# A change to a kernel

A Trainium2 kernel in Tile for eight cores. Each change is traced through the code before it is run; then its result is given, and at the end why.

## The inputs

From the reference program:

~~~python
kernel_name = 'mk_sandwich_d1_jaxref_r8_a1e629'
~~~

The reference program's inputs, by name, type and shape, before any split over the cores:

~~~text
L0_attn_x: bfloat16 [4, 256, 256]
L0_attn_Wq: bfloat16 [256, 256]
L0_attn_Wk: bfloat16 [256, 256]
L0_attn_Wv: bfloat16 [256, 256]
L0_attn_Wo: bfloat16 [256, 256]
L0_ffn_ln1_w: bfloat16 [256]
L0_ffn_ln2_w: bfloat16 [256]
L0_ffn_Wq: bfloat16 [256, 4096]
L0_ffn_Wk: bfloat16 [256, 512]
L0_ffn_Wv: bfloat16 [256, 512]
L0_ffn_Wo: bfloat16 [4096, 256]
L0_ffn_Wr: bfloat16 [256, 32]
L0_ffn_expert_bias: bfloat16 [32]
L0_ffn_Wg: bfloat16 [32, 256, 128]
L0_ffn_Wu: bfloat16 [32, 256, 128]
L0_ffn_Wd: bfloat16 [32, 128, 256]
L0_ffn_Wsg: bfloat16 [256, 128]
L0_ffn_Wsu: bfloat16 [256, 128]
L0_ffn_Wsd: bfloat16 [128, 256]
~~~

## The kernel

This version passes the check below.

~~~python
import math
import numpy as np
import concourse.bass as bass
from concourse import mybir
F32 = mybir.dt.float32
F16 = mybir.dt.float16
BF = mybir.dt.bfloat16
I32 = mybir.dt.int32
AF = mybir.ActivationFunctionType
ALU = mybir.AluOpType
AX = mybir.AxisListType
PE, ACT, DVE, POOL = (getattr(mybir.EngineType, n) for n in ("PE", "Activation", "DVE", "Pool"))
EPS = 1e-5
SHIFTB = 22.0
CAPB = 105.0
CLIP = 3.75
LNS = 2.0**-28
BIG = 1e4
SCA = 0.25
SCB = 1.0 / math.sqrt(128.0)
NEG = 1e30
def input_shard_spec():
    return {"L0_attn_x": (("core_a", "core_b"), None, None)}
def _tables():
    i = np.arange(128)
    tok = np.stack([2 * i, 2 * i + 1])
    keys = np.arange(256)
    inv = 1.0 / 10000.0 ** (np.arange(0, 128, 2, dtype=np.float64) / 128)
    ang = inv[:, None] * tok.reshape(-1)[None, :]
    cos, sin = np.cos(ang), np.sin(ang)
    kang = inv[:, None] * keys[None, :]
    kcos, ksin = np.cos(kang), np.sin(kang)
    rope = [
        np.concatenate([cos, cos]),
        np.concatenate([sin, sin]),
        np.concatenate([kcos, kcos]),
        np.concatenate([-ksin, ksin]),
        np.concatenate([ksin, ksin]),
        np.concatenate([kcos, -kcos]),
    ]
    qa, qb = tok[:, :64], tok[:, 64:]
    ka, kb = keys[:128], keys[128:]
    ma = (ka[:, None, None] <= qa[None]).astype(np.float64).reshape(128, 128)
    mb = (kb[:, None, None] <= qb[None]).astype(np.float64).reshape(128, 128)
    cen = np.eye(256) - 1.0 / 256
    cen = cen.reshape(2, 128, 256).transpose(1, 0, 2).reshape(128, 512)
    seen = np.stack([ma, np.ones_like(ma), mb], axis=1).reshape(128, 384) > 0
    first = np.concatenate([ma, mb, cen, np.where(seen, CAPB / SCB, -BIG)], axis=1).astype(np.float16)
    return first, np.concatenate(rope, axis=1).astype(np.float16)
def kernel(tc, ins, outs):
    nc = tc.nc
    V, S, G, T = nc.vector, nc.scalar, nc.gpsimd, nc.tensor
    out = outs[0]
    first_np, rope_np = _tables()
    first_d = nc.inline_tensor(first_np, "tabfirst")
    rope_d = nc.inline_tensor(rope_np, "tabrope")
    r = V.partition_id() % 2
    with (
        tc.sbuf_pool(name="w", bufs=1) as W,
        tc.sbuf_pool(name="tmp", bufs=2) as TMP,
        tc.manual_schedule(engines={PE, ACT, DVE, POOL}),
    ):
        S.preload_act_table_set("natural_log_exp_and_others")
        cache = {}
        def tl(name, shape, dt, tag=None):
            if name not in cache:
                kw = {"tag": tag} if tag else {}
                cache[name] = W.tile(shape, dt, name=name, **kw)
            return cache[name]
        x = tl("x", [128, 2, 256], BF)
        nc.sync.dma_start(out=x[:].rearrange("p t d -> p (t d)"), in_=ins["L0_attn_x"][0].rearrange("(i t) d -> i (t d)", t=2))
        wa = {}
        for n, eng in (("Wq", nc.scalar), ("Wk", nc.sync), ("Wv", nc.scalar), ("Wo", nc.sync)):
            wa[n] = tl("a" + n, [128, 2, 256], BF)
            eng.dma_start(out=wa[n][:], in_=ins["L0_attn_" + n].rearrange("(c p) i -> p c i", p=128))
        first = tl("first", [128, 1152], F16)
        nc.sync.dma_start(out=first[:], in_=first_d[:, :])
        maskA = first[:, 0:256]
        limitB = first[:, 768:1152].rearrange("p (a q) -> p a q", a=3)
        center = first[:, 256:768].rearrange("p (c n) -> p c n", c=2)
        wk = tl("wk", [128, 2, 512], BF)
        wks = tl("wks", [128, 2, 512], BF)
        wv = tl("wv", [128, 2, 512], BF)
        nc.sync.dma_start(out=wk[:], in_=ins["L0_ffn_Wk"].rearrange("(c p) n -> p c n", p=128))
        rope = tl("rope", [128, 1536], F16)
        nc.sync.dma_start(out=rope[:], in_=rope_d[:, :])
        cosq, sinq = rope[:, 0:256], rope[:, 256:512]
        ktab = rope[:, 512:1536].rearrange("p (a n) -> p a n", a=2)
        nc.sync.dma_start(out=wv[:], in_=ins["L0_ffn_Wv"].rearrange("(c p) n -> p c n", p=128))
        wq = tl("wq", [128, 2, 4096], BF)
        for i in range(4):
            nc.sync.dma_start(out=wq[:, :, i * 1024 : (i + 1) * 1024], in_=ins["L0_ffn_Wq"][:, i * 1024 : (i + 1) * 1024].rearrange("(c p) n -> p c n", p=128))
        wo = tl("wo", [128, 32, 256], BF)
        for i in range(4):
            nc.sync.dma_start(out=wo[:, i * 8 : (i + 1) * 8, :], in_=ins["L0_ffn_Wo"][i * 1024 : (i + 1) * 1024, :].rearrange("(h p) n -> p h n", p=128))
        wsg = tl("wsg", [128, 2, 128], BF)
        wsu = tl("wsu", [128, 2, 128], BF)
        wsd = tl("wsd", [128, 256], BF)
        nc.sync.dma_start(out=wsg[:], in_=ins["L0_ffn_Wsg"].rearrange("(p c) n -> p c n", c=2))
        nc.sync.dma_start(out=wsu[:], in_=ins["L0_ffn_Wsu"].rearrange("(p c) n -> p c n", c=2))
        wg, wu, wd = [], [], []
        for i in range(4):
            g_ = tl(f"wg{i}", [128, 8, 2, 128], BF)
            u_ = tl(f"wu{i}", [128, 8, 2, 128], BF)
            d_ = tl(f"wd{i}", [128, 8, 256], BF)
            nc.sync.dma_start(out=g_[:].rearrange("p e c i -> p e (c i)"), in_=ins["L0_ffn_Wg"][i * 8 : i * 8 + 8].rearrange("e (p c) i -> p e (c i)", c=2))
            nc.sync.dma_start(out=u_[:].rearrange("p e c i -> p e (c i)"), in_=ins["L0_ffn_Wu"][i * 8 : i * 8 + 8].rearrange("e (p c) i -> p e (c i)", c=2))
            if i == 0:
                nc.sync.dma_start(out=wsd[:], in_=ins["L0_ffn_Wsd"][:, :])
            nc.sync.dma_start(out=d_[:], in_=ins["L0_ffn_Wd"][i * 8 : i * 8 + 8].rearrange("e p n -> p e n"))
            wg.append(g_)
            wu.append(u_)
            wd.append(d_)
        wz = tl("wz", [128, 512], BF)
        V.memset(wz[:], 0.0)
        identb = tl("identb", [128, 128], BF)
        ident = tl("ident", [128, 128], F16)
        ones = tl("ones", [128, 128], BF)
        cst = tl("cst", [128, 8], F32)
        G.memset(identb[:], 1.0)
        G.affine_select(out=identb[:], in_=identb[:], pattern=[[1, 128]], base=0, channel_multiplier=-1, compare_op=ALU.is_equal, fill=0.0)
        G.tensor_copy(out=ident[:], in_=identb[:])
        identf = tl("identf", [128, 128], F32)
        for i, v in enumerate((EPS, -SHIFTB, math.log(LNS), EPS * EPS, 1e-30)):
            G.memset(cst[:, i : i + 1], v)
        eps_c, shift_c, lns_c, eps2_c, tiny_c = (cst[:, i : i + 1] for i in range(5))
        wT = {}
        for n in ("Wq", "Wk"):
            wT[n] = tl("T" + n, [128, 2, 16, 32], BF)
            G.memset(wT[n][:], 0.0)
        wop = tl("wop", [128, 2, 16, 32], BF)
        VA = tl("VA", [128, 2, 16, 32], F16)
        G.memset(wop[:], 0.0)
        G.tensor_copy(out=wop[:, :, :, 0:16], in_=wa["Wo"][:].rearrange("p o (h d) -> p o h d", d=16))
        G.memset(VA[:], 0.0)
        G.memset(ones[:], 1.0)
        ln1 = tl("ln1", [128, 2], BF)
        ln2 = tl("ln2", [128, 2], BF)
        ebias = tl("ebias", [128, 32], BF)
        wr = tl("wr", [128, 2, 32], BF)
        G.dma_start(out=ln1[:], in_=ins["L0_ffn_ln1_w"].rearrange("(c p) -> p c", p=128), allow_slow_non_contiguous=True)
        G.dma_start(out=ln2[:], in_=ins["L0_ffn_ln2_w"].rearrange("(p c) -> p c", c=2))
        G.dma_start(out=ebias[:], in_=ins["L0_ffn_expert_bias"][:].partition_broadcast(128))
        G.dma_start(out=wr[:], in_=ins["L0_ffn_Wr"].rearrange("(p c) n -> p c n", c=2))
        wks_v = wks[:].rearrange("p c (k s d) -> p (c k) s d", k=4, s=2)
        wk_v = wk[:].rearrange("p c (k s d) -> p (c k) s d", k=4, s=2)
        for s in range(2):
            G.tensor_copy(out=wks_v[:, :, s, :], in_=wk_v[:, :, 1 - s, :])
        ln1f = tl("ln1f", [128, 2], F32)
        ln2f = tl("ln2f", [128, 2], F32)
        ebf = tl("ebf", [128, 32], F32)
        cos_o = tl("cos_o", [128, 128], F16)
        sin_o = tl("sin_o", [128, 128], F16)
        limit_o = tl("limit_o", [128, 3, 64], F16)
        def own_tables():
            for dst, src in ((cos_o, cosq), (sin_o, sinq)):
                V.tensor_copy(out=dst[:].rearrange("p (o n) -> p o n", o=1), in_=src.rearrange("p (t n) -> p t n", t=2)[:, bass.ds(r, 1), :])
            V.tensor_copy(out=limit_o[:].rearrange("p a (o n) -> p a o n", o=1), in_=limitB.rearrange("p a (t n) -> p a t n", t=2)[:, :, bass.ds(r, 1), :])
        acc = tl("acc", [128, 2], F32)
        rB = tl("rB", [128, 32], F32)
        def rsqrt(dst, src, n, bias=eps_c, scale=1.0):
            lnv = TMP.tile([128, 2], F32, name="lnv")
            S.activation(lnv[:, 0:n], src, AF.Ln, bias=bias, scale=scale)
            S.activation(dst, lnv[:, 0:n], AF.Exp, scale=-0.5)
        def stats(src, mv):
            st = TMP.tile([128, 6], F32, name="bnst")
            V.bn_stats(out=st[:], in_=src)
            V.bn_aggr(out=mv, in_=st[:])
        onef = tl("onef", [128, 1], F32)
        G.memset(onef[:], 1.0)
        ok = tl("ok", [128, 6], F32)
        clip = tl("clip", [128, 512], F16)
        def clipped(c):
            qk = cache["QK"][:, c].rearrange("p a q -> p (a q)")
            sq = tl("clipq", [128, 512], F16)
            G.tensor_tensor(out=sq[:], in0=qk, in1=qk, op=ALU.mult)
            G.tensor_tensor(out=sq[:] if c else clip[:], in0=sq[:], in1=sq[:], op=ALU.mult)
            if c:
                G.tensor_tensor(out=clip[:], in0=clip[:], in1=sq[:], op=ALU.add)
        def in_range(part):
            okr = tl("okr", [128, 32], F32)
            if part == 0:
                V.tensor_reduce(ok[:, 4:5], clip[:], axis=AX.X, op=ALU.max)
            elif part == 1:
                V.tensor_scalar(ok[:, 4:5], ok[:, 4:5], CLIP**4 - 2.0, None, ALU.is_lt)
                V.tensor_scalar(okr[:], rB[:], math.exp(SHIFTB - CAPB + 1), None, ALU.is_gt)
                V.tensor_reduce(ok[:, 1:2], acc[:, 0:2], axis=AX.X, op=ALU.add)
            else:
                V.scalar_tensor_tensor(okr[:], rB[:], 1e36, okr[:], ALU.is_lt, ALU.mult, accum_out=ok[:, 0:1])
                V.scalar_tensor_tensor(ok[:, 3:4], ok[:, 1:2], 100.0, ok[:, 4:5], ALU.is_lt, ALU.mult)
                V.scalar_tensor_tensor(ok[:, 3:4], ok[:, 0:1], 32.0, ok[:, 3:4], ALU.is_ge, ALU.mult)
        def rows_in_range(PB):
            oki = tl("oki", [1, 1], I32)
            pk = PB.tile([1, 1], F32, name="pk", tag="b")
            T.matmul(pk[:], ok[:, 3:4], onef[:], start=True, stop=True)
            V.tensor_copy(out=oki[:], in_=pk[:])
            return oki
        def attention(safe, PO):
            scores_pool = tc.psum_pool(name="ps", bufs=2)
            PS = scores_pool.__enter__()
            def bank():
                return PO.tile([128, 512], F32, name="o", tag="o")
            def warm(n):
                ps = bank()
                for _ in range(n):
                    T.matmul(ps[:], wz[:, 0:128], wz[:], start=True, stop=True)
            dia = tl("dia", [128, 2, 128], F16)
            def diagonal(t, scale):
                V.tensor_scalar(dia[:, t, :], ident[:], scale, None, ALU.mult)
            def transposes(src, dst, evac):
                pt = [PO.tile([128, 256], F32, name="pt", tag="o") for _ in range(2)]
                for c in range(2):
                    for t in range(2):
                        T.matmul(pt[c][:].rearrange("p (i t) -> p t i", t=2)[:, t], src[:, t, c * 128 : c * 128 + 128], dia[:, t, :], start=True, stop=True)
                for c in range(2):
                    evac(c, dst[:, c, :], pt[c][:])
            def weight(n):
                pt = PO.tile([128, 2, 2, 128], BF, name="ptw", tag="o")
                for ic in range(2):
                    for oc in range(2):
                        T.transpose(pt[:, ic, oc, :], wa[n][:, oc, ic * 128 : ic * 128 + 128], identb[:])
                if n == "Wv":
                    wT[n] = tl("T" + n, [128, 2, 256], BF)
                    V.tensor_copy(out=wT[n][:], in_=pt[:].rearrange("p i o q -> p i (o q)"))
                else:
                    S.mul(wT[n][:, :, :, 0:16], pt[:].rearrange("p i o (h d) -> p i (o h) d", d=16), 0.5 if n == "Wq" else 2.0)
            mv = tl("mv0", [128, 2, 2], F32)
            rs = tl("rs0", [128, 2], F32)
            for t in range(2):
                stats(x[:, t, :], mv[:, t, :])
            rsqrt(rs[:], mv[:, :, 1], 2)
            h = tl("h", [128, 2, 256], F16)
            for t in range(2):
                V.tensor_scalar(h[:, t, :], x[:, t, :], mv[:, t, 0:1], None, ALU.subtract)
            if not safe:
                warm(5)
                weight("Wq")
                weight("Wk")
                warm(2)
            for t in range(2):
                diagonal(t, rs[:, t : t + 1])
            hT = tl("hT", [128, 2, 256], F16)
            transposes(h, hT, lambda c, o, i: (V.tensor_copy if c else S.copy)(out=o, in_=i))
            if not safe:
                weight("Wv")
            QK = tl("QK", [128, 4, 2, 256], F16)
            def qk(c):
                ps = bank()
                for i, n in enumerate(("Wq", "Wk")):
                    for ic in range(2):
                        rhs = hT[:, ic, :].rearrange("p (s f t) -> p s t f", s=2, t=2) if i == 0 else hT[:, ic, :]
                        T.matmul(ps[:, i * 256 : i * 256 + 256], wT[n][:, ic, 4 * c : 4 * c + 4, :].rearrange("p h d -> p (h d)"), rhs, start=ic == 0, stop=ic == 1)
                dst = QK[:, c].rearrange("p a q -> p (a q)")
                if safe:
                    S.copy(out=dst, in_=ps[:])
                else:
                    V.tensor_scalar(dst, ps[:], CLIP, -CLIP, ALU.min, ALU.max)
            def valuesA():
                pv = bank()
                for k in range(2):
                    for ic in range(2):
                        T.matmul(pv[:, k * 256 : k * 256 + 256], hT[:, ic, k * 128 : k * 128 + 128], wT["Wv"][:, ic, :], start=ic == 0, stop=ic == 1)
                V.tensor_copy(out=VA[:, :, :, 0:16], in_=pv[:].rearrange("p (k h d) -> p k h d", k=2, d=16))
            PA = tl("big", [128, 6144], F16)[:].bitcast(BF).rearrange("p (h q) -> p h q", h=16)
            if safe:
                bT = tl("bT", [128, 256], BF)
                V.tensor_scalar(bT[:], maskA, 0.5, -NEG, ALU.is_lt, ALU.mult)
                bQ = tl("bQ", [128, 2, 128], BF)
                pt = PO.tile([128, 2, 128], BF, name="ptb", tag="o")
                for s in range(2):
                    T.transpose(pt[:, s, :], bT[:, s * 128 : s * 128 + 128], identb[:])
                V.tensor_copy(out=bQ[:], in_=pt[:])
                nmx = tl("nmx", [128, 4], F32)
                nmb = tl("nmb", [128, 4], BF)
                dg = tl("dg", [128, 4, 128], BF)
            def neg_max(ps, col):
                V.tensor_reduce(nmx[:, col : col + 1], ps, axis=AX.X, op=ALU.max, negate=True)
                V.tensor_copy(out=nmb[:, col : col + 1], in_=nmx[:, col : col + 1])
                V.tensor_scalar(nmx[:, col : col + 1], nmb[:, col : col + 1], 1.0, None, ALU.mult)
                V.tensor_scalar(dg[:, col, :], identb[:], nmx[:, col : col + 1], None, ALU.mult)
            sA_ = {}
            def scoresA(hp):
                c, j0 = hp // 2, 2 * (hp % 2)
                ps = PS.tile([128, 2, 512], F32, name="s", tag="s")
                for i in range(2):
                    rows = slice(32 * (j0 + i), 32 * (j0 + i) + 16)
                    q, k = QK[rows, c, 0, :], QK[rows, c, 1, :]
                    if safe:
                        for s in range(2):
                            pm = bank()
                            T.matmul(pm[:, 0 : 128 * (s + 1)], q[:, s * 128 : s * 128 + 128], k[:, 0 : 128 * (s + 1)], start=True, stop=False, skip_group_check=True)
                            T.matmul(pm[:, s * 128 : s * 128 + 128], identb[:], bQ[:, s, :], start=False, stop=True, skip_group_check=True)
                            neg_max(pm[:, 0 : 128 * (s + 1)], 2 * i + s)
                    T.matmul(ps[:, i, 0:256], k[:, 0:128], q, start=True, stop=not safe, skip_group_check=True)
                    T.matmul(ps[:, i, 256:384], k[:, 128:256], q[:, 128:256], start=not safe, stop=not safe, skip_group_check=True)
                    if safe:
                        for s in range(2):
                            T.matmul(ps[:, i, s * 128 : s * 128 + 128], ones[:], dg[:, 2 * i + s, :], start=False, stop=False, skip_group_check=True)
                        T.matmul(ps[:, i, 256:384], ones[:], dg[:, 2 * i + 1, :], start=False, stop=False, skip_group_check=True)
                        T.matmul(ps[:, i, 0:128], identb[:], bT[:, 0:128], start=False, stop=False, skip_group_check=True)
                        T.matmul(ps[:, i, 256:384], identb[:], bT[:, 128:256], start=False, stop=True, skip_group_check=True)
                pa = PA[:, 2 * hp : 2 * hp + 2, :]
                sA_[hp] = (pa, ps)
            def expA(hp):
                pa, ps = sA_.pop(hp)
                S.activation(pa, ps[:, :, 0:384], AF.Exp, scale=SCA)
                if not safe:
                    diag = pa.rearrange("p h (a q) -> p h a q", a=3)[:, :, 0:3:2, :]
                    V.tensor_tensor(out=diag, in0=diag, in1=maskA.rearrange("p (a q) -> p a q", a=2).unsqueeze(1).to_broadcast([128, 2, 2, 128]), op=ALU.mult)
            oA, sA = [], []
            def avA(c):
                if c % 2 == 0:
                    oA.append(bank())
                    sA.append(PO.tile([128, 512], F32, name="sA", tag="pw", bufs=1) if c else bank())
                for dst, ls in ((sA[-1], None), (oA[-1], VA)):
                    o = dst[:, (c % 2) * 256 : (c % 2) * 256 + 256]
                    for k in range(2):
                        for j in range(4):
                            hd = 4 * c + j
                            lhs = ones[:, 0:32] if ls is None else VA[:, k, hd, :]
                            rows = slice(32 * j, 32 * j + 32)
                            if k == 0:
                                T.matmul(o[rows, :], lhs, PA[:, hd, 0:256], start=True, stop=False, skip_group_check=True)
                            else:
                                T.matmul(o[rows, 128:256], lhs, PA[:, hd, 256:384], start=False, stop=True, skip_group_check=True)
            OAT = tl("OAT", [128, 4, 256], F16)
            def normA(half):
                ln = TMP.tile([128, 512], F32, name="lnS", tag="f0")
                rb = TMP.tile([128, 512], F32, name="rb", tag="f1")
                S.activation(ln[:], sA[half][:], AF.Ln, bias=tiny_c, scale=LNS)
                S.activation(rb[:], ln[:], AF.Exp, scale=-1.0, bias=lns_c, accum_out=acc[:, half : half + 1])
                for i in range(2):
                    V.tensor_tensor(
                        out=OAT[:, 2 * half + i, :].rearrange("p (t s f) -> p s t f", t=2, s=2),
                        in0=oA[half][:, i * 256 : i * 256 + 256].rearrange("p (s t f) -> p s t f", t=2, s=2),
                        in1=rb[:, i * 256 : i * 256 + 256].rearrange("p (s t f) -> p s t f", t=2, s=2),
                        op=ALU.mult,
                    )
            def project_weight(c2):
                wT["Wo"] = tl("TWo", [128, 4, 256], F16)
                pw = PO.tile([128, 512], F32, name="pwo", tag="pw", bufs=1)
                for i in range(2):
                    c = 2 * c2 + i
                    for oc in range(2):
                        T.matmul(pw[:, i * 256 : i * 256 + 256], wop[:, oc, 4 * c : 4 * c + 4, :].rearrange("p h d -> p (h d)"), center[:, oc, :], start=oc == 0, stop=oc == 1)
                V.tensor_copy(out=wT["Wo"][:, 2 * c2 : 2 * c2 + 2, :].rearrange("p c n -> p (c n)"), in_=pw[:])
            qk(0)
            qk(1)
            xc = tl("xc", [128, 2, 256], F32)
            for t in range(2):
                V.tensor_scalar(xc[:, t, :], x[:, t, :], mv[:, t, 0:1], None, ALU.subtract)
            scoresA(0)
            scoresA(1)
            qk(2)
            expA(0)
            scoresA(2)
            qk(3)
            expA(1)
            scoresA(3)
            valuesA()
            if not safe:
                G.tensor_copy(out=identf[:], in_=identb[:])
                for c in range(3):
                    clipped(c)
                G.tensor_copy(out=ln1f[:], in_=ln1[:])
                G.tensor_copy(out=ln2f[:], in_=ln2[:])
                G.tensor_copy(out=ebf[:], in_=ebias[:])
                clipped(3)
            for hp in range(2, 8):
                expA(hp)
                if hp + 2 < 8:
                    scoresA(hp + 2)
                if not safe and hp in (2, 4):
                    project_weight(hp // 4)
                if hp % 2 == 1:
                    avA(hp // 2 - 1)
            if not safe:
                own_tables()
            normA(0)
            avA(3)
            normA(1)
            wo_ps = [bank(), bank()]
            for c2 in range(2):
                for t in range(2):
                    for c in (2 * c2, 2 * c2 + 1):
                        T.matmul(wo_ps[t][:, 0:256], OAT[:, c, t * 128 : t * 128 + 128], wT["Wo"][:, c, :], start=c == 0, stop=c == 3)
            if not safe:
                warm(9)
            sw1 = tl("sw1", [128, 4], F32)
            rs1 = tl("rs1", [128, 2], F32)
            ss1 = tl("ss1", [128, 4], F32)
            rs2 = tl("rs2", [128, 2], F32)
            xc1 = tl("xc1", [128, 2, 256], F16)
            def mean_square(t, src, dst):
                if t:
                    stats(src, dst[:, 1:3])
                else:
                    sq = TMP.tile([128, 256], F32, name="sqx", tag="f1")
                    S.activation(sq[:], src, AF.Square, scale=1.0 / 16, accum_out=dst[:, 0:1])
            for t in range(2):
                mean_square(t, wo_ps[t][:, 0:256], sw1)
            for t in range(2):
                rsqrt(rs1[:, t : t + 1], sw1[:, 2 * t : 2 * t + 1], 1)
                V.scalar_tensor_tensor(xc1[:, t, :], wo_ps[t][:, 0:256], rs1[:, t : t + 1], xc[:, t, :], ALU.mult, ALU.add)
            for t in range(2):
                mean_square(t, xc1[:, t, :], ss1)
            for t in range(2):
                rsqrt(rs2[:, t : t + 1], ss1[:, 2 * t : 2 * t + 1], 1, bias=eps2_c, scale=1.0 + EPS)
                diagonal(t, rs2[:, t : t + 1])
            hbT = tl("hbT", [128, 2, 256], F16)
            def evac_ln1(c, o, i):
                if c:
                    V.tensor_scalar(o, i, ln1f[:, c : c + 1], None, ALU.mult)
                else:
                    S.activation(o, i, AF.Copy, scale=ln1f[:, c : c + 1])
            transposes(xc1, hbT, evac_ln1)
            hbo = tl("hbo", [128, 2, 128], F16)
            V.tensor_copy(out=hbo[:].unsqueeze(3), in_=hbT[:].rearrange("p c (i t) -> p c i t", t=2)[:, :, :, bass.ds(r, 1)])
            def residuals():
                mo = tl("mo", [128, 1], F32)
                so = tl("so", [128, 1], F32)
                xco = tl("xco", [128, 256], F16)
                x1o = tl("x1o", [128, 256], F32)
                hso = tl("hso", [128, 256], F32)
                rso = tl("rso", [128, 1], F32)
                V.tensor_copy(out=mo[:], in_=mv[:, bass.ds(r, 1), 0])
                V.tensor_copy(out=so[:], in_=ss1[:].rearrange("p (t k) -> p t k", k=2)[:, bass.ds(r, 1), 0])
                V.tensor_copy(out=xco[:].rearrange("p (o n) -> p o n", o=1), in_=xc1[:, bass.ds(r, 1), :])
                rsqrt(rso[:], so[:], 1)
                G.tensor_scalar(hso[:], xco[:], rso[:], None, ALU.mult)
                G.tensor_scalar(x1o[:], xco[:], mo[:], None, ALU.add)
            KR = tl("KR", [128, 4, 2, 256], F16)
            VB = tl("VB", [128, 2, 4, 129], F16)
            if not safe:
                G.memset(VB[:, :, :, 128:129], 1.0)
            def keys(kv):
                ps = bank()
                for a, w in enumerate((wk, wks)):
                    for ic in range(2):
                        T.matmul(ps[:, a * 256 : a * 256 + 256], w[:, ic, kv * 128 : kv * 128 + 128], hbT[:, ic, :], start=ic == 0, stop=ic == 1)
                k16 = TMP.tile([128, 512], F16, name="k16", tag="t0")
                S.copy(out=k16[:], in_=ps[:])
                return k16
            def rotate(kv, k16):
                engs = (V, G if kv >= 2 else V)
                ms = [TMP.tile([128, 512], F16, name=f"m{a}", tag=f"t{1 + a}") for a in range(2)]
                for a, eng in enumerate(engs):
                    eng.tensor_tensor(out=ms[a][:], in0=k16[:], in1=ktab[:, a, :], op=ALU.mult)
                for a, eng in enumerate(engs):
                    eng.tensor_tensor(out=KR[:, kv, a, :], in0=ms[a][:, 0:256], in1=ms[a][:, 256:512], op=ALU.add)
            def values(k):
                ps = bank()
                for ic in range(2):
                    T.matmul(ps[:], hbT[:, ic, k * 128 : k * 128 + 128], wv[:, ic, :], start=ic == 0, stop=ic == 1)
                S.copy(out=VB[:, k, :, 0:128], in_=ps[:].rearrange("p (v d) -> p v d", v=4))
            QC = tl("big", [128, 6144], F16)[:, 0:4096].rearrange("p (g q) -> p g q", g=8)
            QS = tl("QS", [128, 8, 512], F16)
            def queries(g):
                ps = bank()
                for i in range(4):
                    hd = 4 * g + i
                    for ic in range(2):
                        T.matmul(ps[:, i * 128 : i * 128 + 128], wq[:, ic, hd * 128 : hd * 128 + 128], hbo[:, ic, :], start=ic == 0, stop=ic == 1)
                q16 = TMP.tile([128, 512], F16, name="q16", tag="f1")
                S.copy(out=q16[:], in_=ps[:])
                turn(G, QS, sin_o, g, q16)
                if g < 3:
                    turn(V, QC, cos_o, g, q16)
                else:
                    later.append((g, q16))
            def turn(eng, dst, tab, g, q16):
                eng.tensor_tensor(
                    out=dst[:, g, :].rearrange("p (h q) -> p h q", h=4),
                    in0=q16[:].rearrange("p (h q) -> p h q", h=4),
                    in1=tab[:].unsqueeze(1).to_broadcast([128, 4, 128]),
                    op=ALU.mult,
                )
            later = []
            if safe:
                bTo = tl("bTo", [128, 2, 64], BF)
                V.tensor_scalar(bTo[:], limit_o[:, 0:3:2, :], 0.0, -NEG, ALU.is_lt, ALU.mult)
                bF = tl("bF", [128, 2, 128], BF)
                V.memset(bF[:], 0.0)
                V.memset(bF[:, 1, 0:64], -NEG)
                V.tensor_copy(out=bF[:, 0, 0:64], in_=bTo[:, 0, :])
                V.tensor_copy(out=bF[:, 1, 64:128], in_=bTo[:, 1, :])
                bQo = tl("bQo", [128, 2, 128], BF)
                pt = PO.tile([128, 2, 128], BF, name="ptb", tag="o")
                for s in range(2):
                    T.transpose(pt[:, s, :], bF[:, s, :], identb[:])
                V.tensor_copy(out=bQo[:], in_=pt[:])
            OB = {}
            OBT = tl("OBT", [128, 32, 128], F16)
            st = {}
            PBt = [tl(f"pB{i}", [128, 4, 256], BF) for i in range(2)]
            if not safe:
                for i in range(2):
                    G.memset(PBt[i][:, :, 0:64], 0.0)
            def parts(g):
                return (slice(0, 2), slice(2, 4)) if g in (0, 7) else (slice(0, 4),)
            def scoresB(g):
                kv = g // 2
                qc, qs = QC[:, g, :], QS[:, g, :]
                half = lambda q: q.rearrange("p (h q) -> p h q", h=4)[:, :, 64:128]
                sa, sb = sa_t[g % 2][:], sb_t[:, 256 * (g % 2) : 256 * (g % 2) + 256]
                if safe:
                    for i in range(4):
                        pm = bank()
                        for a, q in enumerate((qc, qs)):
                            T.matmul(pm[:, 0:256], q[:, i * 128 : i * 128 + 128], KR[:, kv, a, :], start=a == 0, stop=False, skip_group_check=True)
                        T.matmul(pm[:, 0:256], identb[:], bQo[:].rearrange("p a k -> p (a k)"), start=False, stop=True, skip_group_check=True)
                        neg_max(pm[:, 0:256], i)
                T.matmul(sa, KR[:, kv, 0, 0:128], qc, start=True, stop=False, skip_group_check=True)
                T.matmul(sa, KR[:, kv, 1, 0:128], qs, start=False, stop=not safe, skip_group_check=True)
                T.matmul(sb, KR[:, kv, 0, 128:256], half(qc), start=True, stop=False, skip_group_check=True)
                T.matmul(sb, KR[:, kv, 1, 128:256], half(qs), start=False, stop=not safe, skip_group_check=True)
                if safe:
                    T.matmul(sa, ones[:], dg[:].rearrange("p h q -> p (h q)"), start=False, stop=False, skip_group_check=True)
                    T.matmul(sb, ones[:], dg[:, :, 64:128], start=False, stop=False, skip_group_check=True)
                    T.matmul(sa.rearrange("p (h q) -> p h q", h=4)[:, :, 0:64], identb[:], bTo[:, 0, :].unsqueeze(1).to_broadcast([128, 4, 64]), start=False, stop=True, skip_group_check=True)
                    T.matmul(sb, identb[:], bTo[:, 1, :].unsqueeze(1).to_broadcast([128, 4, 64]), start=False, stop=True, skip_group_check=True)
                sc = None
                if not safe:
                    sc = TMP.tile([128, 4, 192], F32, name="sc", tag="f0")
                    sah = sa.rearrange("p (h s q) -> p h s q", h=4, s=2)
                    sbh = sb.rearrange("p (h q) -> p h q", h=4)
                    for hs in parts(g):
                        n = hs.stop - hs.start
                        V.tensor_tensor(out=sc[:, hs, 64:192].rearrange("p h (s q) -> p h s q", s=2), in0=sah[:, hs], in1=limit_o[:, 0:2, :].unsqueeze(1).to_broadcast([128, n, 2, 64]), op=ALU.min)
                        V.tensor_tensor(out=sc[:, hs, 0:64], in0=sbh[:, hs], in1=limit_o[:, 2, :].unsqueeze(1).to_broadcast([128, n, 64]), op=ALU.min)
                st[g] = (sa, sb, sc)
            def expB(g):
                sa, sb, sc = st[g]
                p = PBt[g % 2]
                if safe:
                    S.activation(p[:, :, 128:256], sa.rearrange("p (h q) -> p h q", h=4), AF.Exp, scale=SCB)
                    S.activation(p[:, :, 64:128], sb.rearrange("p (h q) -> p h q", h=4), AF.Exp, scale=SCB)
                else:
                    for hs in parts(g):
                        S.activation(p[:, hs, 64:256], sc[:, hs, :], AF.Exp, scale=SCB, bias=shift_c)
                st[g] = p
            def avB(g):
                kv = g // 2
                p = st[g]
                po = bank()
                n = 3 if g < 7 else 2
                c0 = 256 * (g % 2) if g < 7 else 0
                oo = [b.rearrange("p (h d) -> p h d", d=129) for b in (po[:, 0 : 129 * n], o1_t[:, c0 : c0 + 129 * (4 - n)])]
                ov = [oo[i // n][:, i % n, :] for i in range(4)]
                for i, o in enumerate(ov):
                    for k in range(2):
                        T.matmul(o, p[:, i, 128 * (1 - k) : 128 * (2 - k)], VB[:, k, kv, :], start=i in (0, n) and k == 0, stop=k == 1, skip_group_check=True)
                st[g] = oo
            def normB(g):
                oo = st.pop(g)
                su = TMP.tile([128, 4], F32, name="su")
                n = 3 if g < 7 else 2
                pieces = (slice(0, n), slice(n, 4))
                for o, hs in zip(oo, pieces):
                    V.tensor_scalar(su[:, hs], o[:, :, 128], 1e-37, None, ALU.max)
                while later:
                    turn(V, QC, cos_o, *later.pop(0))
                V.reciprocal(rB[:, 4 * g : 4 * g + 4], su[:])
                OB[g] = ob = TMP.tile([128, 4, 128], F16, name="ob")
                for o, hs in list(zip(oo, pieces))[:: -1 if g < 7 else 1]:
                    k = hs.stop - hs.start
                    if k > 1 or g >= 4:
                        V.tensor_tensor(out=ob[:, hs, :], in0=o[:, :, 0:128], in1=rB[:, 4 * g + hs.start : 4 * g + hs.stop].unsqueeze(2).to_broadcast([128, k, 128]), op=ALU.mult)
                return oo[1][:, 0, 0:128]
            def norm_last(g, o):
                S.activation(OB[g][:, 3, :], o, AF.Copy, scale=rB[:, 4 * g + 3 : 4 * g + 4])
            def transB(g):
                pt = PO.tile([128, 512], F16, name="ptB", tag="o")
                for i in range(4):
                    T.transpose(pt[:, i * 128 : i * 128 + 128], OB[g][:, i, :], ident[:])
                return pt
            def evacB(g, pt):
                S.copy(out=OBT[:, 4 * g : 4 * g + 4, :].rearrange("p h q -> p (h q)"), in_=pt[:])
            pw = PO.tile([128, 512], F32, name="pw", tag="pw", bufs=1)[:, 0:256]
            def proj(g, heads=range(4)):
                for hd in [4 * g + i for i in heads]:
                    T.matmul(pw, OBT[:, hd, :], wo[:, hd, :], start=hd == 0, stop=hd == 31)
            scores_pool.__exit__(None, None, None)
            stack = tc.psum_pool(name="pq", bufs=1)
            PQ = stack.__enter__()
            sa_t = [PQ.tile([128, 512], F32, name=f"sa{i}") for i in range(2)]
            sb_t = PQ.tile([128, 512], F32, name="sb")
            o1_t = PQ.tile([128, 512], F32, name="o1")
            rotate(0, keys(0))
            queries(0)
            queries(1)
            k16 = keys(1)
            queries(2)
            values(0)
            scoresB(0)
            values(1)
            rotate(1, k16)
            scoresB(1)
            expB(0)
            for g in range(8):
                avB(g)
                if g == 0:
                    queries(3)
                if g >= 1:
                    pt = transB(g - 1)
                if g >= 2:
                    proj(g - 2)
                if g + 1 < 8:
                    expB(g + 1)
                o1 = normB(g)
                if g + 2 < 8:
                    scoresB(g + 2)
                if g >= 1:
                    evacB(g - 1, pt)
                if g < 4:
                    norm_last(g, o1)
                if g + 4 < 8:
                    queries(g + 4)
                if g in (0, 2):
                    rotate(2 + g // 2, keys(2 + g // 2))
                if g == 3:
                    residuals()
            for h0, copy in ((0, S.copy), (2, V.tensor_copy)):
                pt = PO.tile([128, 256], F16, name="ptB", tag="o")
                for i in range(2):
                    T.transpose(pt[:, i * 128 : i * 128 + 128], OB[7][:, h0 + i, :], ident[:])
                proj(6, range(h0, h0 + 2))
                copy(out=OBT[:, 28 + h0 : 30 + h0, :].rearrange("p h q -> p (h q)"), in_=pt[:])
            proj(7)
            x2 = tl("x2", [128, 256], F32)
            V.tensor_tensor(out=x2[:], in0=pw, in1=cache["hso"][:], op=ALU.add)
            stack.__exit__(None, None, None)
        def moe(safe, PG, PB, PY):
            x2 = cache["x2"]
            py = PY.tile([128, 512], F32, name="py")
            def warm(n):
                for _ in range(0 if safe else n):
                    T.matmul(py[:], wz[:, 0:128], wz[:], start=True, stop=True)
            sq = tl("sq", [128, 256], F32)
            ss = tl("ss", [128, 1], F32)
            V.scalar_tensor_tensor(sq[:], x2[:], 1.0 / 256, x2[:], ALU.mult, ALU.mult, accum_out=ss[:])
            rt = tl("rt", [128, 1], F32)
            rsqrt(rt[:], ss[:], 1)
            x2h = tl("x2h", [128, 2, 128], F16)
            V.tensor_copy(out=x2h[:], in_=x2[:].rearrange("p (m c) -> p c m", c=2))
            tt = tl("tt", [128, 2, 128], F16)
            V.tensor_scalar(tt[:], x2h[:], rt[:], None, ALU.mult)
            tT = tl("tT", [128, 2, 128], F16)
            warm(5)
            pt = PB.tile([128, 2, 128], F16, name="ptt", tag="b")
            for c in range(2):
                T.transpose(pt[:, c, :], tt[:, c, :], ident[:])
            for c in range(2):
                V.tensor_scalar(tT[:, c, :], pt[:, c, :], ln2f[:, c : c + 1], None, ALU.mult)
            if not safe:
                in_range(0)
            T.matmul(py[:, 0:256], identf[:], x2[:], start=True, stop=False, skip_group_check=True)
            pz = PB.tile([128, 32], F32, name="pz", tag="b")
            for c in range(2):
                T.matmul(pz[:], tT[:, c, :], wr[:, c, :], start=c == 0, stop=c == 1)
            gus, sls, acts = {}, {}, {}
            def gate_up(u):
                n = 1 if u is None else 4
                gus[u] = [PG.tile([128, 512], F32, name=f"g{gu}", tag=f"g{gu}") for gu in range(2)]
                for gu in range(2):
                    for i in range(n):
                        for c in range(2):
                            if u is None:
                                lhs = (wsg, wsu)[gu][:, c, :]
                            else:
                                e = 4 * u + i
                                lhs = (wg, wu)[gu][e // 8][:, e % 8, c, :]
                            T.matmul(gus[u][gu][:, i * 128 : i * 128 + 128], lhs, tT[:, c, :], start=c == 0, stop=c == 1)
            gate_up(None)
            gate_up(0)
            gate_up(1)
            sg = tl("sg", [128, 32], F32)
            S.activation(sg[:], pz[:], AF.Exp, scale=-1.0)
            V.tensor_scalar(sg[:], sg[:], 1.0, None, ALU.add)
            rr = tl("rr", [128, 32], F32)
            V.reciprocal(rr[:], sg[:])
            rbias = tl("rbias", [128, 32], F32)
            V.tensor_tensor(out=rbias[:], in0=rr[:], in1=ebf[:], op=ALU.add)
            m8 = tl("m8", [128, 8], F32)
            V.max(m8[:], rbias[:])
            wsel = tl("wsel", [128, 32], F32)
            wsum = tl("wsum", [128, 1], F32)
            V.scalar_tensor_tensor(wsel[:], rbias[:], m8[:, 7:8], rr[:], ALU.is_ge, ALU.mult, accum_out=wsum[:])
            winv = tl("winv", [128, 1], F32)
            V.reciprocal(winv[:], wsum[:])
            wn = tl("wn", [128, 32], F16)
            V.tensor_scalar(wn[:], wsel[:], winv[:], None, ALU.mult)
            wnT = tl("wnT", [32, 128], F16)
            WB = tl("big", [128, 6144], F16)[:, 0:4096].rearrange("p (g q) -> p g q", g=8)
            row = tl("QS", [128, 8, 512], F16)[0:1]
            ptw = PB.tile([32, 128], F16, name="ptw2", tag="b")
            T.transpose(ptw[:], wn[:], ident[:])
            if not safe:
                in_range(1)
            V.tensor_copy(out=wnT[:], in_=ptw[:])
            nc.sync.dma_start(out=row.rearrange("o g (i q) -> o (g i) q", i=4), in_=wnT[:])
            wbs = {u: WB[:, u, :] for u in range(1, 8)}
            def bcast(u):
                if u < 2:
                    pb = PB.tile([128, 512], F32, name="pb", tag="b")
                    for i in range(4):
                        T.matmul(pb[:, i * 128 : i * 128 + 128], ident[0:32, 4 * u + i : 4 * u + i + 1].to_broadcast([32, 128]), wnT[:], start=True, stop=True)
                    if u:
                        S.copy(out=WB[:, u, :], in_=pb[:])
                    else:
                        wbs[u] = pb
                else:
                    G.partition_broadcast(WB[:, u, :], row[:, u, :])
            def parts(u):
                return (slice(0, 128),) if u is None else (slice(0, 256), slice(256, 512)) if u in (0, 7) else (slice(0, 512),)
            def silu(u):
                sls[u] = sl = TMP.tile([128, 512], F16, name="sl", tag="t0")
                for part in parts(u):
                    S.activation(sl[:, part], gus[u][0][:, part], AF.Silu)
            def gated(u):
                up, sl = gus.pop(u)[1], sls.pop(u)
                acts[u] = act = TMP.tile([128, 512], BF, name="act", tag="t1")
                sw = sl if u is None else TMP.tile([128, 512], F16, name="sw", tag="t2")
                if u is not None:
                    for part in parts(u):
                        V.tensor_tensor(out=sw[:, part], in0=sl[:, part], in1=wbs[u][:, part], op=ALU.mult)
                for part in parts(u):
                    V.tensor_tensor(out=act[:, part], in0=up[:, part], in1=sw[:, part], op=ALU.mult)
            def down(u):
                act = acts.pop(u)
                for i in range(1 if u is None else 4):
                    rhs = wsd[:] if u is None else wd[(4 * u + i) // 8][:, (4 * u + i) % 8, :]
                    T.matmul(py[:, 0:256], act[:, i * 128 : i * 128 + 128], rhs, start=False, stop=u == 7 and i == 3, skip_group_check=True)
            silu(None)
            silu(0)
            bcast(0)
            gated(None)
            if not safe:
                in_range(2)
            gate_up(2)
            silu(1)
            bcast(1)
            for k in range(2, 8):
                bcast(k)
            found = None
            for k in range(1, 8):
                if k > 2:
                    gate_up(k)
                gated(k - 1)
                if k > 1:
                    silu(k)
                down(k - 2 if k > 1 else None)
                if not safe:
                    if k == 3:
                        found = rows_in_range(PB)
            gated(7)
            down(6)
            down(7)
            S.preload_act_table_set("abs_reciprocal_sqrt_and_small")
            y = tl("y", [128, 256], F32)
            stats(py[:, 0:256], mvy[:])
            S.activation(ry[:], mvy[:, 1:2], AF.Abs_reciprocal_sqrt, bias=eps_c)
            V.tensor_scalar(y[:], py[:, 0:256], mvy[:, 0:1], None, ALU.subtract)
            return found
        def layer(safe):
            with tc.psum_pool(name="po", bufs=3) as PO:
                attention(safe, PO)
            with tc.psum_pool(name="pg", bufs=3) as PG, tc.psum_pool(name="pb", bufs=1) as PB, tc.psum_pool(name="py", bufs=1) as PY:
                return moe(safe, PG, PB, PY)
        mine = tl("mine", [128, 256], BF)
        every = tl("every", [128, 8, 256], BF)
        mvy = tl("mvy", [128, 2], F32)
        ry = tl("ry", [128, 1], F32)
        def finish():
            V.scalar_tensor_tensor(mine[:], cache["y"][:], ry[:], cache["x1o"][:], ALU.mult, ALU.add)
        oki = layer(False)
        good = nc.values_load(oki[0:1, 0:1])
        with tc.If(good < 128, preferred_fallthrough_block=False) as cmp:
            layer(True)
            finish()
        with cmp.Else():
            finish()
        quarters = [slice(32 * i, 32 * i + 32) for i in range(4)]
        dst = out.rearrange("b (i t) d -> i b (t d)", t=2)
        with tc.collective(replica_groups=[list(range(8))], shared_outs=[every[:]], sems=4) as cc:
            for recv, rows in zip(cc.sems, quarters):
                cc.remote_dma_broadcast_einops(every[rows], mine[rows], remote_sem=recv, repeat="R p f -> S p R f")
            for recv, rows in zip(cc.sems, quarters):
                cc.wait_inc(recv, 16, acquire=[every[rows]])
        for rows, eng in zip(quarters, (nc.sync, nc.scalar) * 2):
            eng.dma_start(out=dst[rows], in_=every[rows].rearrange("p (b t) f -> p b (t f)", t=2))
~~~

## The check

Each version is built for the chip and then run in the instruction-level simulator with its race detector on. The run must end, and the outputs must be finite and agree with the reference within bounds. A version can fail by a data race, a semaphore race, a deadlock, NaN or inf, wrong values, a read of memory that it has not written, or a refusal by the build. The simulator fills memory that was never written with NaN and refuses most reads of bytes that still belong to an earlier tile. Tile gives a tile its slot at its first write; tiles of one tag take their slots in the order in which the code first writes them, while other ready work may be reordered; a deadlock over slots is found when the kernel is built.

## Change 1, to the kernel above

~~~diff
--- before.py
+++ after.py
@@ -628,6 +628,8 @@
                 copy(out=OBT[:, 28 + h0 : 30 + h0, :].rearrange("p h q -> p (h q)"), in_=pt[:])
             proj(7)
             x2 = tl("x2", [128, 256], F32)
+            x2h = tl("x2h", [128, 2, 128], F16)
+            V.tensor_tensor(out=x2h[:].rearrange("p c m -> p m c"), in0=pw.rearrange("p (m c) -> p m c", c=2), in1=cache["hso"][:].rearrange("p (m c) -> p m c", c=2), op=ALU.add)
             V.tensor_tensor(out=x2[:], in0=pw, in1=cache["hso"][:], op=ALU.add)
             stack.__exit__(None, None, None)
         def moe(safe, PG, PB, PY):
@@ -636,33 +638,40 @@
             def warm(n):
                 for _ in range(0 if safe else n):
                     T.matmul(py[:], wz[:, 0:128], wz[:], start=True, stop=True)
+            x2h = cache["x2h"]
             sq = tl("sq", [128, 256], F32)
             ss = tl("ss", [128, 1], F32)
-            V.scalar_tensor_tensor(sq[:], x2[:], 1.0 / 256, x2[:], ALU.mult, ALU.mult, accum_out=ss[:])
+            S.activation(sq[:], x2h[:].rearrange("p c m -> p (c m)"), AF.Square, scale=1.0 / 16, accum_out=ss[:])
             rt = tl("rt", [128, 1], F32)
+            nrt = tl("nrt", [128, 1], F32)
             rsqrt(rt[:], ss[:], 1)
-            x2h = tl("x2h", [128, 2, 128], F16)
-            V.tensor_copy(out=x2h[:], in_=x2[:].rearrange("p (m c) -> p c m", c=2))
-            tt = tl("tt", [128, 2, 128], F16)
-            V.tensor_scalar(tt[:], x2h[:], rt[:], None, ALU.mult)
+            traw = tl("traw", [128, 2, 128], F16)
             tT = tl("tT", [128, 2, 128], F16)
-            warm(5)
+            drt = tl("drt", [128, 128], F16)
+            warm(1)
             pt = PB.tile([128, 2, 128], F16, name="ptt", tag="b")
             for c in range(2):
-                T.transpose(pt[:, c, :], tt[:, c, :], ident[:])
+                T.transpose(pt[:, c, :], x2h[:, c, :], ident[:])
             for c in range(2):
-                V.tensor_scalar(tT[:, c, :], pt[:, c, :], ln2f[:, c : c + 1], None, ALU.mult)
-            if not safe:
-                in_range(0)
-            T.matmul(py[:, 0:256], identf[:], x2[:], start=True, stop=False, skip_group_check=True)
+                V.tensor_scalar(traw[:, c, :], pt[:, c, :], ln2f[:, c : c + 1], None, ALU.mult)
+            V.tensor_scalar(drt[:], ident[:], rt[:], None, ALU.mult)
+            V.tensor_scalar(nrt[:], rt[:], -1.0, None, ALU.mult)
+            warm(2)
             pz = PB.tile([128, 32], F32, name="pz", tag="b")
             for c in range(2):
-                T.matmul(pz[:], tT[:, c, :], wr[:, c, :], start=c == 0, stop=c == 1)
+                T.matmul(pz[:], traw[:, c, :], wr[:, c, :], start=c == 0, stop=c == 1)
+            ps2 = [PG.tile([128, 512], F32, name=f"g{c}", tag=f"g{c}") for c in range(2)]
+            for c in range(2):
+                T.matmul(ps2[c][:, 0:128], x2h[:, c, :], drt[:], start=True, stop=True)
+            for c in range(2):
+                V.tensor_scalar(tT[:, c, :], ps2[c][:, 0:128], ln2f[:, c : c + 1], None, ALU.mult)
+            T.matmul(py[:, 0:256], identf[:], x2[:], start=True, stop=False, skip_group_check=True)
             gus, sls, acts = {}, {}, {}
-            def gate_up(u):
+            def gate_up(u, halves=(0, 1)):
                 n = 1 if u is None else 4
-                gus[u] = [PG.tile([128, 512], F32, name=f"g{gu}", tag=f"g{gu}") for gu in range(2)]
-                for gu in range(2):
+                if 0 in halves:
+                    gus[u] = [PG.tile([128, 512], F32, name=f"g{gu}", tag=f"g{gu}") for gu in range(2)]
+                for gu in halves:
                     for i in range(n):
                         for c in range(2):
                             if u is None:
@@ -673,9 +682,9 @@
                             T.matmul(gus[u][gu][:, i * 128 : i * 128 + 128], lhs, tT[:, c, :], start=c == 0, stop=c == 1)
             gate_up(None)
             gate_up(0)
-            gate_up(1)
+            gate_up(1, (0,))
             sg = tl("sg", [128, 32], F32)
-            S.activation(sg[:], pz[:], AF.Exp, scale=-1.0)
+            S.activation(sg[:], pz[:], AF.Exp, scale=nrt[:])
             V.tensor_scalar(sg[:], sg[:], 1.0, None, ALU.add)
             rr = tl("rr", [128, 32], F32)
             V.reciprocal(rr[:], sg[:])
@@ -695,8 +704,9 @@
             row = tl("QS", [128, 8, 512], F16)[0:1]
             ptw = PB.tile([32, 128], F16, name="ptw2", tag="b")
             T.transpose(ptw[:], wn[:], ident[:])
+            gate_up(1, (1,))
             if not safe:
-                in_range(1)
+                in_range(0)
             V.tensor_copy(out=wnT[:], in_=ptw[:])
             nc.sync.dma_start(out=row.rearrange("o g (i q) -> o (g i) q", i=4), in_=wnT[:])
             wbs = {u: WB[:, u, :] for u in range(1, 8)}
@@ -736,6 +746,7 @@
             bcast(0)
             gated(None)
             if not safe:
+                in_range(1)
                 in_range(2)
             gate_up(2)
             silu(1)
~~~

### Trace

1. The diff, hunk by hunk.
 - End of `attention`: a new V write of `x2h` (F16, `[128,2,128]`) from `pw` (PSUM, tag `pw`) and `hso`, placed before the write of `x2`.
 - Top of `moe`: the square sum moves from V on `x2` to S on `x2h`. `tt` goes; `traw`, `drt` and `nrt` come. `warm(5)` becomes `warm(1)` and `warm(2)` on `py`. `pz` (tag `b`) is built from `traw`. `ps2` takes one tile in each of tags `g0` and `g1`, and `tT` is read from it. `in_range(0)` leaves this place.
 - `gate_up` gains `halves`, and `gate_up(1)` is split around the `ptw` transpose.
 - The `sg` Exp takes `scale=nrt[:]`.
 - `in_range(0)` goes where `in_range(1)` was; `in_range(1)` goes just before `in_range(2)`.

2. The new `x2h` write. The output `x2h[:].rearrange("p c m -> p m c")` has shape [128,128,2] with steps 1 and 128. Both inputs are "p (m c) -> p m c", also [128,128,2]. Hence x2h[p,c,m] = x2[p,2m+c], which the removed `tensor_copy` also produced. Is the instruction legal? The Trainium skill (PSUM) allows VectorE at most one tensor input from PSUM; `pw` is that one and `hso` is in SBUF. The F16 output goes to SBUF, so the 4-byte rule for PSUM writes does not apply.

3. Who writes `x2h` under that name before `cache["x2h"]`? `attention` runs before `moe` in `layer`, and its `tl("x2h", ...)` fills the cache. In the safe layer the cache hits and the tile is written anew, after the fast layer's reads, which Tile tracks as write-after-read. `pw` now has two V readers, both after `proj(7)`. Could a bank of the PO pool be reused by `py` before the second read? A tile's release depends on all its accessors, so both adds hold it.

4. The square sum. Square with scale 1/16 gives x²/256, and `accum_out=ss` is F32; the same form stands in `mean_square`. The order of elements does not change the sum. The values are now F16-rounded, about 2^-11 relative each, which nearly cancels over 256 terms. `sq` has no other reader.

5. Router scaling. `traw[:, c, :]` is x2h transposed, times ln2, without rt. `T.matmul(pz[:], traw[:, c, :], wr[:, c, :], ...)` gives [token, expert], with tokens on partitions. `nrt` is [128,1] per token, −rt. Exp(nrt·pz) = exp(−rt·z), as before. Is a pointer scale legal? The skill's ScalarE page gives scale as an immediate or a per-partition pointer. Range: the old code also held x2 in F16; multiplying by ln2 adds no large factor on what is printed. Rounding steps are x2h and traw, against x2h, tt and tT before, so expert selection does not get coarser.

6. The `tT` path. `T.matmul(ps2[c][:, 0:128], x2h[:, c, :], drt[:], ...)`: lhsT is [token, m] and rhs is the diagonal [token, token], so out[m, token] = x2h[token,c,m]·rt[token]. Times `ln2f[:, c]`, with feature 2m+c on partition m: `ln2` is loaded "(p c) -> p c", which agrees. `drt` in F16 costs about 2^-11 relative per token. rt is at most 1/sqrt(1e-5) = 316, within F16.

7. PSUM count. PG is 3 bufs × 2 tags = 6 banks, PB 1, PY 1: 8 of 8, unchanged.

8. Slots of `g0`, in write order: ps2[0] slot 0, None slot 1, u=0 slot 2, u=1 needs a fourth. Could this stop PE? ps2[0]'s last reader is `V.tensor_scalar(tT[:, 0, :], ...)`, and `gate_up(None)` already needs `tT`, so slot 0 is free by then. For `g1`: ps2[1] slot 0, None, u=0, then u=1 written after `ptw`; slot 0 is freed by the second `tT` write. The early `tile()` call for gus[1][1] takes no slot. u=2 then takes None's slots, freed by `silu(None)` and `gated(None)`, both issued before `gate_up(2)`. For u=3 the slots of u=0 are freed by `silu(0)` and `gated(0)` (k=1), before k=3. u=7 takes those of u=4, freed in `gated(4)` at k=5. No hold.

9. Slots of `b`, one bank: pt, pz, ptw, pb, pb, pk. pz waits for both `traw` reads of pt. ptw waits for the Exp read of pz. pb(0) waits for the `wnT` copy. Does any wait form a ring with engine order? V runs traw, drt, nrt, tT, then the sg add. PE runs transposes, warm(2), pz, ps2, the py identity matmul, gate_ups, ptw. S runs Square, Ln, Exp, then Exp of pz. The chain is transposes → traw → pz; rt → drt → ps2 → tT → gate_up; pz and nrt → Exp → sg → wn → ptw → wnT. Every producer precedes its consumer in its own queue. `drt` on V waits only on S, and S waits only on `x2h`. `gate_up(1,(0,))` before ptw waits on nothing after ptw. It closes.

10. `gate_up(1,(1,))`: does it find `gus[1]`? The first call had 0 in halves and created the list; `gated(1)` pops it at k=2, later. `silu(1)` reads half 0 only, after that half's matmuls. All 4×2 matmuls of each half are issued, with start at c==0.

11. `py`. The warm matmuls each start and overwrite; `warm(2)` stands before `T.matmul(py[:, 0:256], identf[:], x2[:], start=True...)`, so it cannot wipe the residual. After it only `down` writes `py`, with start=False and the bits set on those columns. In the safe layer warm is empty and the identity matmul is the first write.

12. The moved checks. `in_range(0)` writes `ok[:, 4:5]` from `clip`, which is complete since the attention phase and shares no tile with `big`. `in_range(1)` follows it on V, then `in_range(2)`. The DVE page warns that a same-engine read-after-write needs a semaphore; Tile issues it from tracked accesses. `ok[:, 3:4]` is written before `rows_in_range` at k==3. `acc` and `rB` are not rewritten between. `ok[:, 4:5]` is still reduced before it is compared.

13. Other operands. Pointer scalars and their inputs all start at partition 0, so no quadrants differ. The transpose takes F16 in, F16 `pt` out. Growth is 512 + 256 + 32 bytes less `tt`'s 512; the total is nowhere near decided by that.

14. Weighing. No certain or schedule-dependent fault was found. The riskiest new access is the fourth `g0`/`g1` tile in three slots; it is closed by the `tT` reads of `ps2`, which every `gate_up` already depends on. A small residual doubt is a changed expert choice at a near tie, which would show as wrong values. The forecast is a pass.

Verdict before the run: it passes the check (chance of passing: 89 in 100).

### Result

The version passed the check.

## Why change 1 passed

A near version read memory that it had not written, or went out of bounds:

~~~text
concourse.bass_interp.WorkerFailure: Worker process crashed during simulation: 1 (exit code 1), 2 (exit code 1), 3 (exit code 1), 4 (exit code 1), 5 (exit code 1), 6 (exit code 1), 7 (exit code 1), 8 (exit code 1)
Worker 1 raised RuntimeError: Attempt to read data for sbuf tensor ok_209 (id: 56) accessed memory that's uninitialized
(The other workers' errors are in this exception's `raised`, and on stderr.)
~~~

From that version to this one:

~~~diff
--- before.py
+++ after.py
@@ -707,5 +707,5 @@
             gate_up(1, (1,))
             if not safe:
-                in_range(1)
+                in_range(0)
             V.tensor_copy(out=wnT[:], in_=ptw[:])
             nc.sync.dma_start(out=row.rearrange("o g (i q) -> o (g i) q", i=4), in_=wnT[:])
@@ -747,4 +747,5 @@
             gated(None)
             if not safe:
+                in_range(1)
                 in_range(2)
             gate_up(2)
~~~

The place where the near version broke is the first write of `ok[:, 4:5]`. `in_range(0)` is its only first writer, by `V.tensor_reduce(ok[:, 4:5], clip[:], ...)`, while `in_range(1)` reads the same column in place: `V.tensor_scalar(ok[:, 4:5], ok[:, 4:5], CLIP**4 - 2.0, None, ALU.is_lt)`. Change 1 removes the `in_range(0)` call that stood before the identity matmul, so another call has to run before `in_range(1)`.

In the near version the place after `gate_up(1, (1,))` holds `in_range(1)` and the diff to the passing version adds `in_range(0)` only there. With no reduction issued, the compare reads a column nobody wrote, and the simulator stops with `Attempt to read data for sbuf tensor ok_209` ... `uninitialized`. The message gives the tensor but not the instruction; that it is this compare follows from the code, since columns 0, 1 and 3 are written before they are read and columns 2 and 5 are never read.

Here `in_range(0)` stands after `gate_up(1, (1,))` and `in_range(1)` directly before `in_range(2)`, so the parts run in order 0, 1, 2 on V. The rule, that unwritten memory may as a rule not be read, comes from the stated check and the message.

On a chip. No chip run of this version is shown, and a pass in the simulator leaves that open.

The trace in hindsight. The forecast was right. Step 12 decided it: "`ok[:, 4:5]` is still reduced before it is compared", and that reduction is what the near version lacks. Step 8's slot count holds: three slots per tag, and the fourth tile waits on `ps2` reads that `tT` already requires. Step 9 recounts too: pt, pz, ptw, pb, pb, pk share one bank. Step 13 leaves the space total unformed; the build's acceptance settles it. The pass also settles step 14's doubt about a changed expert choice, for the inputs run.

To carry over. When a change moves the parts of a staged check such as `in_range(0)`, `in_range(1)`, `in_range(2)`, confirm that each part is still called once and that the part which first writes a column precedes the one that updates it in place.
